# A change to a kernel

A Trainium2 kernel in raw Bass. Each change is traced through the code before it is run; then its result is given, and at the end why.

## The inputs

The reference program's inputs, by name, type and shape:

~~~text
L0_attn_hidden_state: float32 [2, 512, 256]
L0_attn_ln_w: float32 [256]
L0_attn_ln_b: float32 [256]
L0_attn_Wk: float32 [256, 256]
L0_attn_Wv: float32 [256, 256]
L0_attn_Wr: float32 [256, 256]
L0_attn_Wo: float32 [256, 256]
L0_attn_mix_k: float32 [256]
L0_attn_mix_v: float32 [256]
L0_attn_mix_r: float32 [256]
L0_attn_time_decay: float32 [256]
L0_attn_current_token_weight: float32 [256]
L0_ffn_router_w: float32 [256, 16]
L0_ffn_router_b: float32 [16]
L0_ffn_expert_w: float32 [256, 256]
L0_ffn_expert_b: float32 [256]
L1_attn_Wq: float32 [256, 256]
L1_attn_Wk: float32 [256, 256]
L1_attn_Wv: float32 [256, 256]
L1_attn_Wb: float32 [256, 16]
L1_attn_Wo: float32 [256, 256]
L1_attn_conv_q: float32 [4]
L1_attn_conv_k: float32 [4]
L1_attn_conv_v: float32 [4]
L1_attn_onorm_w: float32 [16]
L1_ffn_w12: float32 [8, 256, 256]
L1_ffn_w3: float32 [8, 256, 128]
L1_ffn_router_w: float32 [8, 256]
L1_ffn_expert_bias: float32 [8]
L1_ffn_sw1: float32 [1024, 256]
L1_ffn_sw2: float32 [1024, 256]
L1_ffn_sw3: float32 [256, 1024]
~~~

## The kernel

This version passes the check below. Parts that the changes do not touch are left out, as marked.

~~~python
from contextlib import ExitStack
import concourse.bass as bass
from concourse import mybir
F32 = mybir.dt.float32
F32R = mybir.dt.float32r
U32 = mybir.dt.uint32
ALU = mybir.AluOpType
ACT = mybir.ActivationFunctionType
AX_X = mybir.AxisListType.X
P = 128
B, T, D = 2, 512, 256
N = B * T
NT = N // P
TB = T // P
C = D // P
LN_EPS = 1e-5
class Core:
# ... lines 18 to 21 left out
    def weights(self, ins):
# ... lines 23 to 43 left out
        for n, name in enumerate("qkv"):
# ... lines 45 to 65 left out
    def late_weights(self, ins):
# ... lines 67 to 83 left out
        self.ffn_loads = [
# ... lines 85 to 88 left out
            (self.w3, ins["L1_ffn_w3"].rearrange("e (c p) h -> p e c h", p=P)),
            (self.router[:], ins["L1_ffn_router_w"]),
# ... lines 91 to 97 stand in the diff
        for n in groups:
            if n >= len(banks):
                pe.wait_ge(self.sem("ffn_w_replaced"), n - len(banks) + 1)
            for i, tile in enumerate(self.all_tiles()[n]):
                last = self.nc.tensor.transpose(self.ps[:, banks[n % len(banks)], i * P:(i + 1) * P], tile,
                                                self.ident[:])
            last.then_inc(self.sem("ffn_w_turned"), 1)
    def keep_groups(self, act, groups, banks):
        for n in groups:
            act.wait_ge(self.sem("ffn_w_turned"), n + 1)
            self.nc.scalar.copy(four_tiles(self.all_tiles()[n]), self.ps[:, banks[n % len(banks)], :]
                                .rearrange("p (j i f) -> p j i f", j=2, i=2)).then_inc(self.sem("ffn_w_replaced"), 1)
# ... lines 110 to 118 left out
    def up_tiles(self, k):
        SH, a0, groups = self.SH, 4 * k, []
        for which in range(2):
            for c in range(C):
                cols = slice(c * P, (c + 1) * P)
                if a0 < SH:
                    groups.append([(self.sw1, self.sw2)[which][:, a, cols] for a in range(a0, a0 + 4)])
                else:
                    groups.append([self.w12[:, 2 * (a - SH) + which, cols] for a in range(a0, a0 + 4)])
        return groups
# ... lines 129 to 138 left out
    def masks(self, pool, order):
        g = self.nc.gpsimd
        link = chain(pool, order, self.pool_count)
# ... lines 142 to 172 left out
    def sem(self, name):
        if name not in self.named:
            self.named[name] = self.ctx.enter_context(self.nc.semaphore(name))
        return self.named[name]
    def sem_again(self, name, earlier):
        self.named[name] = self.named[earlier]
        return self.named[name]
# ... lines 180 to 184 left out
    def link(ins):
        count[0] += 1
        ins.then_inc(sem, 1)
        eng.wait_ge(sem, count[0])
# ... lines 189 to 191 left out
class Norm:
    def __init__(self, core, name="ln"):
# ... lines 194 to 200 left out
        self.sem, self.heads = core.sem, 0
# ... lines 202 to 206 left out
    def on_dve(self, dve, link, src, dst, ready=None, order=range(NT), arrived=lambda t: None):
        for t in order:
            arrived(t)
            last = self.tile_stats(src, t)
# ... lines 211 to 214 left out
    def shift_by_mean(self, tiles=slice(0, NT)):
        return self.nc.vector.scalar_tensor_tensor(self.shift[:, tiles], self.mv[:, tiles, 0], -1.0, self.inv[:, tiles],
                                                   ALU.mult, ALU.mult)
    def affine(self, src, dst, t):
        return self.nc.scalar.activation(dst[:, t], src[:, t], ACT.Identity, bias=self.shift[:, t:t + 1],
                                         scale=self.inv[:, t:t + 1])
    def head_on_act(self, act, eps, src, dst, tiles):
# ... lines 222 to 224 left out
        for t in tiles:
            self.affine(src, dst, t).then_inc(self.sem("head_on_act"), 1)
    def head_on_dve(self, dve, link):
        self.inverse_std(dve, link)
        self.shift_by_mean().then_inc(self.sem("head_inverse"), 1)
    def normalize_tile(self, src, dst, t):
        return self.nc.vector.tensor_scalar(dst[:, t, :], src[:, t, :], self.mv[:, t, 0:1], self.inv[:, t:t + 1],
                                            ALU.subtract, ALU.mult)
    def tile_stats(self, src, t):
        return self.nc.vector.bn_stats(self.stats[:, t, :], src[:, t, :])
# ... lines 235 to 238 left out
    def inverse_std(self, dve, link, tiles=slice(0, NT)):
# ... lines 240 to 250 left out
def time_mixing(core, ins):
    nc, sem, norm, x = core.nc, core.sem, core.norm, core.x
    KEY, VALUE, GATE, OUT = range(4)
    with ExitStack() as own:
        def sb(name, shape):
            return own.enter_context(nc.sbuf_tensor(name, shape, F32))
# ... lines 257 to 263 left out
        after_bonus = sb("after_bonus", [P, 2, C])
# ... lines 265 to 269 left out
        xl = sb("xl", [P, NT, D])
# ... lines 271 to 281 left out
        ec = w_nat[:].rearrange("p i c h -> p (i c h)").rearrange("p (c b t) -> p c b t", c=C, b=B)
        ed = xl[:].rearrange("p t d -> p (t d)").rearrange("p (c b t) -> p c b t", c=C, b=B)
# ... lines 284 to 290 stand in the diff
        vec_turned, vec_kept = sem("wkv_vec_turned"), sem("wkv_vec_kept")
        w_turned, w_kept = sem("wkv_w_turned"), sem("wkv_w_kept")
        xl_ready, xl_turned, xs_ready = sem("xl_ready"), sem("xl_turned"), sem("xs_ready")
        mix_ready, proj, k_kept, v_kept, r_kept = (sem("mix_ready"), sem("wkv_proj"), sem("wkv_k_kept"), sem("wkv_v_kept"),
# ... lines 295 to 297 left out
        scan_clipped, scan_exp, after_bonus_ready = sem("scan_clipped"), sem("scan_exp"), sem("after_bonus")
        rest_ready = sem("mix_rest")
        den_ready, den_inverse = sem("den_ready"), sem("den_log_then_inverse")
# ... lines 301 to 311 stand in the diff
                for t in range(0, NT, 2):
                    sp.dma_start(x[:, t:t + 2, :], tiles(hidden)[:, t:t + 2, :]).then_inc(x_in[t // 2], 16)
                for i, name in enumerate(["ln_w", "ln_b", "mix_k", "mix_v", "mix_r", "time_decay",
# ... lines 315 to 317 left out
                for i, name in enumerate(["Wk", "Wv", "Wr", "Wo"]):
# ... lines 319 to 324 left out
            def _(pool):
                made = sem("pool_made")
                nc.gpsimd.memset(core.ident[:], 0.0).then_inc(made, 1)
                pool.wait_ge(made, 1)
                nc.gpsimd.affine_select(out=core.ident[:], in_=core.ident[:], compare_op=ALU.not_equal, fill=1.0,
# ... lines 330 to 335 left out
                nc.gpsimd.memset(num[:, :, :, 0:1], 0.0).then_inc(made, 1)
                nc.gpsimd.memset(den[:, :, :, 0:1], 0.0).then_inc(made, 1)
# ... lines 338 to 345 stand in the diff
                pe.wait_ge(sem("pool_made"), 2)
                pe.wait_ge(vec_in, 7 * 16)
                nc.tensor.transpose(ps[:, 4, 0:7 * C], vec_rows[:], core.ident[0:7 * C, 0:7 * C]).then_inc(vec_turned, 1)
                def turn_weight(i):
                    pe.wait_ge(w_in[i], 16)
                    for h in range(C):
                        for o in range(C):
                            last = nc.tensor.transpose(ps[:, i, h * D + o * P:h * D + (o + 1) * P],
                                                       w_nat[:, i, o, h * P:(h + 1) * P], core.ident[:])
                    last.then_inc(w_turned, 1)
                def turn_rows(b):
                    for c in range(C):
                        for t in range(TB):
                            pe.wait_ge(xl_ready, b * TB + t + 1)
                            last = nc.tensor.transpose(ps[:, 4 + 2 * b + c, t * P:(t + 1) * P],
                                                       xl[:, b * TB + t, c * P:(c + 1) * P], core.ident[:])
# ... lines 362 to 371 left out
                def project(i, b):
                    pe.wait_ge(w_kept, 1 if i == KEY else 4)
                    folded = i == KEY or (i == VALUE and b == 0)
                    if folded:
                        pe.wait_ge(mix_ready, b + 1 if i == KEY else B + 1)
# ... lines 377 to 395 left out
                def add_rows(b):
                    for t in tiles_of[b][::2]:
                        nc.tensor.matmul(ps[:, t // 2, :], core.ident[:], xn[:, t:t + 2, :].rearrange("p t d -> p (t d)"),
                                         start=True, stop=False, skip_group_check=True)
                def project_out(b):
                    pe.wait_ge(rw_ready, b + 1)
                    for t in tiles_of[b]:
# ... lines 403 to 411 left out
                pe.wait_ge(core.f_in, core.f_in_total)
                for b in range(B):
# ... lines 414 to 426 stand in the diff
                def root(n, b):
                    act.wait_ge(var_half, n)
                    a(norm.std[:, half_of[b]], norm.mv[:, half_of[b], 1], ACT.Sqrt, bias=core.ln_eps[:]) \
# ... lines 430 to 474 left out
                def scan_factors(b):
                    act.wait_ge(after_bonus_ready, 1)
                    for c in range(C):
                        act.wait_ge(d_ready, C * b + c + 1)
                        a(ed[:, c, b], diff[:, c, b], ACT.Relu, scale=-1.0, bias=after_bonus[:, 0, c:c + 1]) \
                            .then_inc(scan_clipped, 1)
                        a(ec[:, c, b], diff[:, c, b], ACT.Relu, bias=after_bonus[:, 1, c:c + 1]) \
# ... lines 482 to 509 left out
                    invert(b)
                    gates(b)
                a(warm[:, 5:6], core.ln_eps[:], ACT.Sqrt)
# ... lines 513 to 523 stand in the diff
                V = nc.vector
                link = chain(dve, sem("dve_order"), core.dve_count)
                def stats(src, b):
                    for t in tiles_of[b]:
                        last = norm.tile_stats(src, t)
                    link(last)
                def gather(b):
                    for t in tiles_of[b]:
                        last = V.bn_aggr(norm.mv[:, t, :], norm.stats[:, t, :])
                    last.then_inc(var_half, 1)
                def inverse(dst, n, b):
                    dve.wait_ge(std_half, n)
                    link(V.reciprocal(dst[:, half_of[b]], norm.std[:, half_of[b]]))
                def second_variance(b):
                    own = half_of[b]
# ... lines 539 to 541 left out
                def both_norms(b):
                    own = half_of[b]
                    link(V.tensor_tensor(inv_both[:, own], inv_both[:, own], norm.inv[:, own], ALU.mult))
                    for t in tiles_of[b]:
                        V.tensor_scalar(xl[:, t, :], x[:, t, :], norm.mv[:, t, 0:1], inv_both[:, t:t + 1],
                                        ALU.subtract, ALU.mult).then_inc(xl_ready, 1)
                for t in tiles_of[0]:
# ... lines 549 to 551 left out
                for t in tiles_of[1]:
# ... lines 553 to 565 left out
                def mix_keys(b):
# ... lines 567 to 569 left out
                    last.then_inc(mix_ready, 1)
# ... lines 571 to 577 left out
                last.then_inc(mix_ready, 1)
                dve.wait_ge(decay_exp, 1)
                link(V.tensor_scalar(decay[:], decay[:], -1.0, None, ALU.mult))
                link(V.tensor_tensor(after_bonus[:, 0], vec[:, BONUS, :], decay[:], ALU.add))
                V.tensor_scalar(after_bonus[:, 1], after_bonus[:, 0], -1.0, None, ALU.mult) \
# ... lines 583 to 587 left out
                def weights(b):
# ... lines 589 to 593 left out
                    dve.wait_ge(mix_ready, B)
# ... lines 595 to 621 left out
                def out_stats(tiles_):
                    for t in tiles_:
                        dve.wait_ge(rw_proj, (t // 2 + 1) * 2)
                        last = norm.tile_stats(out_rows, t)
                    link(last)
# ... lines 627 to 634 left out
                gated(0)
                dividend(1)
# ... lines 637 to 658 stand in the diff
        self.outer, self.stage = ExitStack(), ExitStack()
        def place(stack, name, shape, dt=F32):
# ... lines 661 to 669 left out
def expert_choice(core, ins, places):
    nc, sem, norm, x, ps = core.nc, core.sem, core.norm, core.x, core.ps
    after = core.norm_after
    E = 16
    K = N // E
    QUARTERS, HALF, PAD = 4, 2, 32
# ... lines 676 to 682 stand in the diff
        return [(to[:, :, n * D:(n + 1) * D], core.w_qkv[:, n]) for n in range(3)] + [(to[:, :, 3 * D:], core.w_beta)]
    with ExitStack() as own:
        def sb(name, shape):
            return own.enter_context(nc.sbuf_tensor(name, shape, F32))
# ... lines 687 to 723 left out
        exp_in, exp_out, probs_ready = sem("exp_in"), sem("exp_out"), sem("probs_ready")
# ... lines 725 to 727 left out
        bias_made = core.pool_count[0] + 10
        masks_made = bias_made + 1 + QUARTERS
        with nc.Block() as block:
            @block.tensor
            def _(pe):
                def stay_warm(bank, count):
                    for _ in range(count):
                        nc.tensor.transpose(ps[:, bank, 0:P], core.ident[:], core.ident[:])
                stay_warm(LATE_BANKS[1], STAY_WARM[0])
                for b in range(B):
                    pe.wait_ge(xf_ready, (b + 1) * TB // 2)
                    pe.wait_ge(sem("head_on_act"), (b + 1) * TB // 2)
                    for c in range(C):
                        for t in range(TB):
                            last = nc.tensor.transpose(ps[:, 2 * b + c, t * P:(t + 1) * P],
                                                       xf[:, b * TB + t, c * P:(c + 1) * P], core.ident[:])
# ... lines 744 to 751 left out
                def experts(t):
                    for c in range(C):
                        nc.tensor.matmul(z[:, t], xf_t[:, c, t * P:(t + 1) * P], core.w_ec[:, c, 0:D],
                                         start=c == 0, stop=False)
                    nc.tensor.matmul(z[:, t], bias_rows[:], bias_r[:], start=False, stop=True) \
# ... lines 757 to 771 stand in the diff
                pe.wait_ge(ties_counted, 1)
                nc.tensor.matmul(ps[:, PICK_BANK, 0:1], to_quarters[:], wanted[:], start=True, stop=False)
                nc.tensor.matmul(ps[:, PICK_BANK, 0:1], minus_before[:], rank[:, HALF * P - 1:HALF * P],
                                 start=False, stop=True).then_inc(limit_and_g, 1)
                for n, (part, own) in enumerate(((over, core.own_strand), (tied, own_least))):
# ... lines 777 to 783 left out
                core.turn_groups(pe, core.turned_late[BEFORE_PICKS:], LATE_BANKS)
                stay_warm(PROB_BANK, STAY_WARM[1])
            @block.gpsimd
            def _(pool):
                link = chain(pool, sem("masks_order"), core.pool_count)
# ... lines 789 to 802 left out
                link(nc.gpsimd.tensor_copy(to_quarters[:].rearrange("p (q j) -> p q j", q=QUARTERS),
                                           core.ident[0:PAD, 0:PAD].unsqueeze(1).to_broadcast([PAD, QUARTERS, PAD])))
# ... lines 805 to 809 left out
            def _(act):
                after.head_on_act(act, core.ln_eps[:], x, xf, range(1, NT, 2))
# ... lines 812 to 814 left out
                act.wait_ge(core.w_in, core.w_in_total)
                for to, source in projections(0):
# ... lines 817 to 822 stand in the diff
                    for tile in pair:
                        nc.scalar.activation(xf[:, tile], z[:, tile], ACT.Identity, scale=1.0 / D,
# ... lines 825 to 828 left out
                    act.wait_ge(z_moments, done + 3)
                    for tile in pair:
# ... lines 831 to 837 stand in the diff
                    norm.affine(z, xf, t).then_inc(sem("tail_normed"), 1)
                core.keep_groups(act, core.turned_late[BEFORE_PICKS:], LATE_BANKS)
            @block.vector
            def _(dve):
                V = nc.vector
                link = chain(dve, sem("dve_order"), core.dve_count)
                after.head_on_dve(dve, link)
                for t in range(0, NT, 2):
                    after.normalize_tile(x, xf, t).then_inc(xf_ready, 1)
# ... lines 847 to 850 left out
                for n, ((to, source), (high, _)) in enumerate(zip(projections(1), projections(0))):
# ... lines 852 to 860 left out
                V.tensor_tensor(logits[:], logits[:], per_tile(low[:]), ALU.subtract).then_inc(exp_in, 1)
# ... lines 862 to 918 left out
                norm.shift_by_mean().then_inc(sem("tail_inverse"), 1)
                for t in range(NT):
                    dve.wait_ge(sem("tail_normed"), TB + t + 1)
                    link(V.tensor_tensor(x[:, t], x[:, t], xf[:, t], ALU.add))
                    last = after.tile_stats(x, t)
                link(last)
                link(after.gather_stats())
def delta_attention(core, ins, places):
    nc, sem, norm, x, ps, ident = core.nc, core.sem, core.norm, core.x, core.ps, core.ident
# ... lines 928 to 932 left out
    GROUPS = NCH // GROUP
    TAPS = 4
    STAY_WARM = 8
# ... lines 936 to 942 left out
    with outer:
# ... lines 944 to 958 left out
        KEYS, QUERIES = 1, 2
        def of(g, which):
            return 2 * g + which
# ... lines 962 to 976 left out
        with stage:
# ... lines 978 to 988 left out
            ROW_BANKS, QK_BANK, V_BANK, K_BANK, Q_BANK = (0, 1), 2, 3, 4, 5
# ... lines 990 to 1002 left out
            with nc.Block() as block:
# ... lines 1004 to 1010 left out
                def _(pe):
# ... lines 1012 to 1037 left out
                    def convolve(n):
                        j, m = n // GROUP, n % GROUP
                        bank = ROW_BANKS[n % 2]
# ... lines 1041 to 1070 left out
                    def turn(g, part):
                        bank, which = ((K_BANK, 1), (Q_BANK, 0))[part - KEYS]
# ... lines 1073 to 1081 left out
                    def stay_warm(count):
                        for _ in range(count):
                            nc.tensor.transpose(ps[:, V_BANK, 0:P], ident[:], ident[:])
# ... lines 1085 to 1186 left out
                def _(dve):
# ... lines 1188 to 1190 left out
                    def normalize(j):
                        core.norm_after.normalize_tile(x, xa, j).then_inc(xa_ready, 1)
# ... lines 1193 to 1273 left out
        minus_made, MINUS = sem("masks_order"), core.pool_count[0] + 1
# ... lines 1275 to 1278 left out
        ALONE, STAY_WARM = 4, 14
# ... lines 1280 to 1292 left out
        after = core.norm_after
        tiles_of = [[b * TB + g for b in range(B)] for g in range(GROUPS)]
# ... lines 1295 to 1301 left out
        terms_ready, READY_BEFORE = core.sem_again("terms_ready", "xl_ready"), NT + TB
        terms_summed, SUMMED_BEFORE = core.sem_again("terms_summed", "xn_ready"), NT
# ... lines 1304 to 1316 left out
        y_var, y_std, y_inverse, y_normed = sem("y_var"), sem("y_std"), sem("tail_inverse"), sem("tail_normed")
# ... lines 1318 to 1338 left out
        def summed_rows(run, start, stop, width):
            first, _, own, bank, at = run
# ... lines 1341 to 1349 left out
        with nc.Block() as block:
            @block.tensor
            def _(pe):
# ... lines 1353 to 1390 left out
                def stay_warm(count):
                    for _ in range(count):
                        nc.tensor.transpose(ps[:, TURN_BANKS[0], 0:P], ident[:], ident[:])
# ... lines 1394 to 1549 left out
            def _(act):
# ... lines 1551 to 1577 left out
                for which, part in enumerate((K_, V_)):
                    nc.scalar.copy(key_value[:, :, :, which], qkv[:, :, part - 1]).then_inc(pairs_ready, 1)
# ... lines 1580 to 1666 left out
            def _(pool):
# ... lines 1668 to 1676 left out
                g_.tensor_scalar(minus_ident, ident[:], -1.0, 0.0, ALU.mult, ALU.add).then_inc(minus_made, 1)
# ... lines 1678 to 1693 left out
            def _(dve):
# ... lines 1695 to 1794 left out
                def stats_y(g):
                    dve.wait_ge(wo_done, g + 1)
                    for b, t in enumerate(tiles_of[g]):
                        last = V.bn_stats(norm.stats[:, t, :], ps[:, OUT_BANKS[g], b * D:(b + 1) * D])
                    link(last)
                    for t in tiles_of[g]:
# ... lines 1801 to 1807 left out
                def add_y(g):
                    for b, t in enumerate(tiles_of[g]):
# ... lines 1810 to 1812 left out
                def stats_x(g):
                    if g < GROUPS - 1:
                        dve.wait_ge(zeroed, 2 + B * (g + 1))
                    for t in tiles_of[g]:
                        last = after.tile_stats(x, t)
                    link(last)
                    for t in tiles_of[g]:
                        last = V.bn_aggr(after.mv[:, t, :], after.stats[:, t, :])
# ... lines 1821 to 1849 left out
def expert_mixture(core, ins, out):
    nc, sem, norm, x, ps, ident = core.nc, core.sem, core.norm, core.x, core.ps, core.ident
    E = 8
    SH = core.SH
    HI, LO = 0, 1
    PRODUCTS = ((HI, HI), (HI, LO), (LO, HI))
    SLOTS = 2 * NT + E - 1
    STEPS, EARLY, LAG = B * SH, 9, 3
    ROW_PARTS = (0, 2, NT)
    RESULT_PARTS = ((0, 8), (8, 16), (16, 20), (20, SLOTS))
    with ExitStack() as own:
        def sb(name, shape, dt=F32):
            return own.enter_context(nc.sbuf_tensor(name, shape, dt))
# ... lines 1863 to 1882 left out
        tiles_of = sb("tiles_of_expert", [P, E])
# ... lines 1884 to 1895 left out
        both, upto_tile = (spare[:, P + k * NT * E:P + (k + 1) * NT * E].rearrange("p (e t) -> p e t", e=E)
                           for k in (2, 3))
# ... lines 1898 to 1904 left out
        after = core.norm_after
# ... lines 1906 to 1911 left out
        xm_hi_kept, xm_lo_kept, hidden_hi, hidden_lo = (sem("xm_hi_kept"), sem("xm_lo_kept"), sem("hidden_hi"),
                                                        sem("hidden_lo"))
        rows_kept = sem("routed_rows_kept")
# ... lines 1915 to 1922 left out
        def quad(k):
            tiles_, a0 = core.up_tiles(k), 4 * k
            groups_ = []
            for which in range(2):
                for c in range(C):
                    if a0 < SH:
                        places = [(gate_r, up_r)[which][:, part, c, a0:a0 + 4, :] for part in (HI, LO)]
                    else:
                        places = [routed_up[:, part, c, a0 - SH:a0 - SH + 4, which * P:(which + 1) * P]
                                  for part in (HI, LO)]
                    groups_.append((tiles_[C * which + c], [four(ap) for ap in places]))
# ... lines 1934 to 1940 left out
        groups = list(quads[0])
        for k in range(1, 4):
            groups += pairs[2 * k - 2] + quads[k] + pairs[2 * k - 1]
        groups += pairs[6] + pairs[7]
# ... lines 1945 to 1951 stand in the diff
        def shared(n):
            return n + 1 if n < EARLY else n + 1 + SLOTS
# ... lines 1954 to 1959 stand in the diff
        def turned_rows(j):
            return ps[:, j % 2, 0:D]
        def ups(n):
            return 2 * (n + 1) if n < EARLY else 2 * (n + 1) + SLOTS
        def up_tile(j):
            return 2 * EARLY + j + 1
        COMBINED = {STEPS - 4: (0, 1), STEPS - 3: (2, 3)}
        shares = core.stored[:, 0:2 * TB * P].rearrange("p (k t f) -> p k t f", k=2, t=TB)
        SHARES_STEP, SHARES_MADE = STEPS - 4, len(groups) + 2 * TB
        ROUTER, TURNED, KEPT_LO = 1, B * C, B * C + C
        Y_READY, HIDDEN_TURNED, X_SHIFTED = NT // 2, 2, 1
        with nc.Block() as block:
            @block.tensor
            def _(pe):
                for c in range(C):
                    last = nc.tensor.transpose(ps[:, 3, c * E:(c + 1) * E], core.router[:, c * P:(c + 1) * P],
                                               ident[0:E, 0:E])
                last.then_inc(xm_turned, 1)
                for b in range(B):
                    pe.wait_ge(xm_ready, (b + 1) * TB // 2)
                    pe.wait_ge(sem("head_on_act"), NT + (b + 1) * TB // 2)
                    for c in range(C):
                        if b and c:
                            pe.wait_ge(xm_kept, ROUTER)
                        for t in range(TB):
                            last = nc.tensor.transpose(ps[:, 2 * b + c, t * P:(t + 1) * P],
                                                       xm[:, b * TB + t, c * P:(c + 1) * P], ident[:])
                        last.then_inc(xm_turned, 1)
                def score():
                    for t in range(NT):
                        if t == 0:
                            pe.wait_ge(xm_kept, ROUTER + C)
                        if t == TB:
                            pe.wait_ge(xm_lo_kept, KEPT_LO)
# ... lines 1994 to 1997 left out
                def count():
                    pe.wait_ge(routed, CHOSEN)
                    for k, weights in enumerate((core.ones[:], upto_own)):
# ... lines 2001 to 2004 left out
                def up(n):
                    b, a = n // SH, n % SH
                    bank = up_bank(n)
# ... lines 2008 to 2017 stand in the diff
                            last = nc.tensor.matmul(ps[:, bank + which, :], w[:, wp, c, a, :],
# ... lines 2019 to 2024 stand in the diff
                    pe.wait_ge(*kept(pairs[a // 2][0]))
                    if n == 0:
                        pe.wait_ge(scores_kept, 1)
                    for t in range(TB):
                        for i, (wp, hp) in enumerate(PRODUCTS):
# ... lines 2030 to 2045 left out
                def own_experts(start, stop):
                    pe.wait_ge(routed, OWNED)
                    _, loaded = nc.values_load_multi_w_load_instructions(
                        owner[0:1, start:stop], engines=[mybir.EngineType.PE], min_val=0, max_val=E - 1,
                        skip_runtime_bounds_check_because="a count of comparisons, clamped to the last expert")
                    expert.update(zip(range(start, stop), loaded))
                def turn_rows(j):
                    if j in ROW_PARTS:
                        pe.wait_ge(rows_in[ROW_PARTS.index(j)], 16)
                    if j >= 2:
                        pe.wait_ge(xm_lo_kept, KEPT_LO + j - 1)
                    else:
                        pe.wait_ge(xm_ready, Y_READY + 2 * (j + 1))
                    for c in range(C):
                        last = nc.tensor.transpose(turned_rows(j)[:, c * P:(c + 1) * P], rows[:, j, c * P:(c + 1) * P],
                                                   ident[:])
                    last.then_inc(xm_turned, 1)
                def up_routed(j):
                    pe.wait_ge(xm_lo_kept, KEPT_LO + j + 1)
                    pe.wait_ge(prod_ready, tile(j - 2) if j >= 2 else shared(EARLY - 2 + j))
                    if j == 0:
                        pe.wait_ge(*kept(groups[-1]))
                    for i, (c, wp, xp) in enumerate((c, *parts) for c in range(C) for parts in PRODUCTS):
# ... lines 2069 to 2072 left out
                def turn_hidden(j):
                    pe.wait_ge(prod_ready, tile(j))
                    if j:
                        pe.wait_ge(hidden_lo, tile(j - 1))
                    nc.tensor.transpose(ps[:, 6, 0:P], routed_hidden[:, j % 3], ident[:]).then_inc(scores_done, 1)
                def down_routed(j):
                    pe.wait_ge(hidden_lo, tile(j))
                    if j:
                        pe.wait_ge(rows_kept, j)
                    for i, (wp, hp) in enumerate(PRODUCTS):
                        last = nc.tensor.matmul(ps[:, 7, 0:D], routed_t[j % 2][:, hp],
                                                routed_down[:, wp, bass.DynSlice(expert[j], 1), :], start=i == 0,
                                                stop=i == len(PRODUCTS) - 1)
                    last.then_inc(down_done, 1)
                for n in range(EARLY):
                    up(n)
                    if n == 0:
                        score()
                    if n == COUNT_STEP:
# ... lines 2092 to 2101 stand in the diff
                        turn_rows(j)
                    if 1 <= j <= SLOTS:
                        up_routed(j - 1)
                    if j >= 3:
                        turn_hidden(j - 3)
                    if j >= 4:
# ... lines 2108 to 2115 stand in the diff
                    if n - LAG == STEPS - 1:
                        combine(TB)
                        combine(TB + 1)
                    if n - LAG >= EARLY:
# ... lines 2120 to 2123 left out
            def _(act):
                a = nc.scalar.activation
                def high_weights(n):
                    nc.scalar.copy(groups[n][1][HI], four_tiles(groups[n][0])).then_inc(kept_act, 1)
                after.head_on_act(act, core.ln_eps[:], x, xm, range(1, NT, 2))
# ... lines 2129 to 2136 left out
                for c in range(C):
                    act.wait_ge(xm_lo_kept, c + 1)
# ... lines 2139 to 2161 left out
                def keep_rows(j):
                    act.wait_ge(down_done, tile(j))
                    nc.scalar.copy(rows[:, j], ps[:, 7, 0:D]).then_inc(rows_kept, 1)
                for n in range(EARLY):
# ... lines 2166 to 2176 left out
                high(EARLY - 1)
                for j in range(SLOTS + 4):
# ... lines 2179 to 2182 left out
                    if j == SLOTS + 2:
                        silu(EARLY)
# ... lines 2185 to 2188 left out
                for n in range(EARLY + 1, STEPS):
                    silu(n)
                    high(n - 1)
                    if n == SHARES_STEP:
                        act.wait_ge(results_out, 16 * (1 + len(RESULT_PARTS)))
                        for k in range(2):
                            for t in range(TB):
                                a(shares[:, k, t], ident[:], ACT.Copy, scale=share[:, k, TB + t:TB + t + 1]) \
# ... lines 2197 to 2205 left out
            def _(sp):
                sp.wait_ge(rows_out, 16 * 2 * NT)
                for part, start in enumerate(ROW_PARTS):
                    stop = (ROW_PARTS + (SLOTS,))[part + 1]
                    sp.wait_ge(*kept(quads[1][-1] if part < 2 else groups[-1]))
                    sp.dma_start(rows[:, start:stop], tiles(core.rows_dram)[:, start:stop, :]) \
                        .then_inc(rows_in[part], 16)
                for start, stop in RESULT_PARTS:
                    sp.wait_ge(rows_kept, stop)
# ... lines 2215 to 2222 left out
            def _(pool):
                link = chain(pool, sem("masks_order"), core.pool_count)
# ... lines 2225 to 2240 left out
            def _(dve):
                V = nc.vector
                link = chain(dve, sem("dve_order"), core.dve_count)
                after.head_on_dve(dve, link)
                for t in range(0, NT, 2):
                    after.normalize_tile(x, xm, t).then_inc(xm_ready, 1)
                def low_weights(n):
                    dve.wait_ge(kept_act, n + 1)
                    V.tensor_tensor(groups[n][1][LO], four_tiles(groups[n][0]), groups[n][1][HI], ALU.subtract) \
                        .then_inc(kept_dve, 1)
                for b in range(B):
                    for n in range(2 * b, 2 * b + 2):
                        low_weights(n)
                    for c in range(C):
                        dve.wait_ge(xm_hi_kept, C * b + c + 1)
                        V.tensor_tensor(xm_r[:, LO, c, b * T:(b + 1) * T], ps[:, C * b + c, :],
                                        xm_r[:, HI, c, b * T:(b + 1) * T], ALU.subtract).then_inc(xm_lo_kept, 1)
                for c in range(C):
                    V.tensor_copy(xm_t[:, c, T:], ps[:, C + c, :]).then_inc(xm_lo_kept, 1)
# ... lines 2260 to 2262 left out
                def choose():
# ... lines 2264 to 2276 left out
                    dve.wait_ge(sem("masks_order"), masks_made)
                    V.tensor_tensor(both.rearrange("p e t -> p t e"), first[:], second[:], ALU.add).then_inc(routed, 1)
                def place_tokens():
# ... lines 2280 to 2286 left out
                    link(V.tensor_reduce(tiles_of[:], weighed, AX_X, ALU.add))
                    link(V.tensor_tensor_scan(end[:], core.ones[:, 0:E], tiles_of[:], 0.0, ALU.mult, ALU.add))
                    link(V.tensor_tensor(tiles_of[:], end[:], tiles_of[:], ALU.subtract))
# ... lines 2290 to 2307 left out
                def product(n):
                    dve.wait_ge(silu_ready, shared(n))
                    dve.wait_ge(up_done, ups(n))
                    if n >= 4:
                        dve.wait_ge(hidden_lo, shared(n - 4))
                    V.tensor_tensor(hidden[:, n % 4, :], gated[:, n % 2, :], ps[:, up_bank(n) + 1, :], ALU.mult) \
                        .then_inc(prod_ready, 1)
                def low(n):
                    dve.wait_ge(hidden_hi, shared(n))
                    V.tensor_tensor(hidden_r[:, n % 2, LO, :], hidden[:, n % 4, :], hidden_r[:, n % 2, HI, :],
                                    ALU.subtract).then_inc(hidden_lo, 1)
                def low_rows(j):
                    dve.wait_ge(xm_hi_kept, TURNED + j + 1)
                    V.tensor_tensor(rows_t[j % 2][:, LO], turned_rows(j).rearrange("p (c f) -> p c f", c=C),
                                    rows_t[j % 2][:, HI], ALU.subtract).then_inc(xm_lo_kept, 1)
# ... lines 2323 to 2328 left out
                def low_routed(j):
                    dve.wait_ge(hidden_hi, tile(j))
                    V.tensor_tensor(routed_t[j % 2][:, LO], ps[:, 6, 0:P], routed_t[j % 2][:, HI], ALU.subtract) \
                        .then_inc(hidden_lo, 1)
# ... lines 2333 to 2345 left out
                def roots(b):
                    norm.inverse_std(dve, link, of_batch[b])
                    norm.shift_by_mean(of_batch[b]).then_inc(norm.var_ready, 1)
# ... lines 2349 to 2414 left out
        core = Core(nc, ctx)
        core.x = core.sb("x", [P, NT, D])
        core.ident = core.sb("ident", [P, P])
        core.ones = core.sb("ones", [P, P])
        core.ln_eps = core.sb("ln_eps", [P, 1])
        core.l2_eps = core.sb("l2_eps", [P, 1])
        core.ps = ctx.enter_context(nc.psum_tensor("ps", [P, 8, 512], F32))
        core.norm = Norm(core)
        core.norm_after = Norm(core, "ln_after")
        core.dve_count, core.pool_count = [0], [0]
# ... lines 2425 to 2453 left out
~~~

## The check

Each version is built for the chip and then run in the instruction-level simulator with its race detector on. The run must end, and the outputs must be finite and agree with the reference within bounds. A version can fail by a data race, a semaphore race, a deadlock, NaN or inf, wrong values, a read of memory that it has not written, or a refusal by the build. The simulator fills memory that was never written with NaN and refuses most reads of bytes that still belong to an earlier tile.

## Change 1, to the kernel above

~~~diff
--- before.py
+++ after.py
@@ -91,7 +91,7 @@
             (self.expert_bias[:], ins["L1_ffn_expert_bias"].partition_broadcast(P)),
         ]
         self.f_in_total = 16 * len(self.ffn_loads)
-        self.turned_early = (range(0, 2), range(2, 4), range(4, 6), range(6, 12))
+        self.turned_early = (range(0, 2), range(2, 4), range(4, 7), range(7, 12))
         self.turned_late = range(12, len(self.all_tiles()))
         self.turn_banks = range(4, 8)
     def turn_groups(self, pe, groups, banks):
@@ -284,7 +284,7 @@
         LN_W, LN_B, MIX_K, MIX_V, MIX_R, DECAY, BONUS = range(7)
         out_rows = core.ps[:, 0:4, :].rearrange("p a (s d) -> p (a s) d", s=2)
         BEFORE = -3.0e38
-        STAY_WARM = 18
+        WARM_PER_TILE = 5
         CAP = 40.0
         w_in, vec_in = [sem(f"wkv_w_in_{n}") for n in range(4)], sem("wkv_vec_in")
         x_in = [sem(f"x_in_{n}") for n in range(NT // 2)]
@@ -301,11 +301,14 @@
         rw_ready, rw_proj, xn_ready = sem("rw_ready"), sem("rw_proj"), sem("xn_ready")
         var_half, std_half = sem("ln_var_half"), sem("ln_std_half")
         tail_inverse, tail_normed = sem("tail_inverse"), sem("tail_normed")
+        tail_rows, ROWS_BEFORE = core.sem_again("tail_rows_done", "after_bonus"), 1
+        first_inverse, INVERSE_BEFORE = core.sem_again("first_tail_inverse", "mix_ready"), B + 1
         after = core.norm_after
         ps = core.ps
         hidden = ins["L0_attn_hidden_state"].rearrange("b t d -> (b t) d")
         tiles_of = [range(b * TB, (b + 1) * TB) for b in range(B)]
         half_of = [slice(b * TB, (b + 1) * TB) for b in range(B)]
+        added_by_pool = *tiles_of[0], TB + 1, TB + 3
         with nc.Block() as block:
             @block.sync
             def _(sp):
@@ -338,8 +341,11 @@
                 nc.gpsimd.memset(cap[:], CAP).then_inc(made, 1)
                 core.masks(pool, sem("masks_order"))
                 link = chain(pool, sem("masks_order"), core.pool_count)
-                for t in tiles_of[0]:
-                    pool.wait_ge(xl_ready, NT + t + 1)
+                for t in added_by_pool:
+                    if t < TB:
+                        pool.wait_ge(xl_ready, NT + t + 1)
+                    else:
+                        pool.wait_ge(tail_normed, t - TB + 1)
                     link(nc.gpsimd.tensor_tensor(x[:, t], x[:, t], xl[:, t], ALU.add))
             @block.tensor
             def _(pe):
@@ -414,13 +420,24 @@
                     pe.wait_ge(r_kept, C * (b + 1))
                     core.turn_groups(pe, core.turned_early[b], core.turn_banks)
                     project_out(b)
-                for groups in core.turned_early[B:]:
-                    core.turn_groups(pe, groups, core.turn_banks)
-                idle = core.turned_early[-1][-1]
+                def stay_warm(bank):
+                    for n in range(WARM_PER_TILE):
+                        nc.tensor.transpose(ps[:, bank, 0:P], core.ident[:], core.ident[:])
+                core.turn_groups(pe, core.turned_early[2], core.turn_banks)
+                idle = core.turned_early[3][0]
+                pe.wait_ge(sem("ffn_w_replaced"), idle - len(core.turn_banks) + 1)
+                for n in range(TB):
+                    pe.wait_ge(xl_ready, NT + n + 1)
+                    stay_warm(core.turn_banks[idle % len(core.turn_banks)])
+                for n in range(TB):
+                    pe.wait_ge(tail_normed, n + 1)
+                    stay_warm(core.turn_banks[idle % len(core.turn_banks)])
+                core.turn_groups(pe, core.turned_early[3], core.turn_banks)
+                idle = core.turned_early[3][0]
                 pe.wait_ge(sem("ffn_w_replaced"), idle + 1)
-                for n in range(STAY_WARM):
-                    nc.tensor.transpose(ps[:, core.turn_banks[idle % len(core.turn_banks)], 0:P], core.ident[:],
-                                        core.ident[:])
+                for n in range(2):
+                    pe.wait_ge(tail_rows, ROWS_BEFORE + NT - 2 + n)
+                    stay_warm(core.turn_banks[idle % len(core.turn_banks)])
             @block.scalar
             def _(act):
                 a = nc.scalar.activation
@@ -513,11 +530,15 @@
                 for groups in core.turned_early[:B]:
                     core.keep_groups(act, groups, core.turn_banks)
                 root(5, 0)
-                core.keep_groups(act, core.turned_early[2], core.turn_banks)
+                act.wait_ge(first_inverse, INVERSE_BEFORE + 1)
+                for t in tiles_of[0]:
+                    norm.affine(out_rows, xl, t).then_inc(xl_ready, 1)
+                core.keep_groups(act, core.turned_early[2][:1], core.turn_banks)
                 root(6, 1)
                 act.wait_ge(tail_inverse, 1)
                 for t in tiles_of[1]:
                     norm.affine(out_rows, xl, t).then_inc(tail_normed, 1)
+                core.keep_groups(act, core.turned_early[2][1:], core.turn_banks)
                 core.keep_groups(act, core.turned_early[3], core.turn_banks)
             @block.vector
             def _(dve):
@@ -637,22 +658,26 @@
                 gated(1)
                 out_stats(tiles_of[0])
                 gather(0)
-                out_stats(tiles_of[1][:2])
+                out_stats(tiles_of[1][:1])
                 inverse(norm.inv, 5, 0)
-                for t in tiles_of[0]:
-                    norm.normalize_tile(out_rows, xl, t).then_inc(xl_ready, 1)
-                out_stats(tiles_of[1][2:])
+                norm.shift_by_mean(half_of[0]).then_inc(first_inverse, 1)
+                out_stats(tiles_of[1][1:])
                 gather(1)
                 inverse(norm.inv, 6, 1)
                 norm.shift_by_mean(half_of[1]).then_inc(tail_inverse, 1)
-                for n, t in enumerate(tiles_of[0]):
-                    dve.wait_ge(sem("masks_order"), core.pool_count[0] - TB + n + 1)
-                    after.tile_stats(x, t)
+                def tail_stats(t):
+                    if t in added_by_pool:
+                        before = core.pool_count[0] - len(added_by_pool)
+                        dve.wait_ge(sem("masks_order"), before + added_by_pool.index(t) + 1)
+                    after.tile_stats(x, t).then_inc(tail_rows, 1)
+                for t in tiles_of[0]:
+                    tail_stats(t)
                 for t in tiles_of[1]:
-                    dve.wait_ge(tail_normed, t - TB + 1)
-                    link(V.tensor_tensor(x[:, t], x[:, t], xl[:, t], ALU.add))
-                    last = after.tile_stats(x, t)
-                link(last)
+                    if t not in added_by_pool:
+                        dve.wait_ge(tail_normed, t - TB + 1)
+                        link(V.tensor_tensor(x[:, t], x[:, t], xl[:, t], ALU.add))
+                    tail_stats(t)
+                dve.wait_ge(tail_rows, ROWS_BEFORE + NT)
                 link(after.gather_stats())
 class AttentionPlaces:
     def __init__(self, nc):
@@ -676,7 +701,7 @@
     LOGIT_BANK, PROB_BANK, PICK_BANK = 4, 5, 6
     LATE_BANKS = (4, 7)
     STAY_WARM = 21, 64
-    BEFORE_PICKS = 7
+    AT_LOGITS, BEFORE_PICKS = 2, 9
     w_hi_kept = core.sem("proj_w_high")
     def projections(part):
         to = places.w_r[:, part]
@@ -757,15 +782,16 @@
                         .then_inc(z_done, 1)
                 pe.wait_ge(sem("masks_order"), bias_made)
                 experts(0)
-                experts(1)
+                pe.wait_ge(exp_in, 1)
+                core.turn_groups(pe, core.turned_late[:AT_LOGITS], LATE_BANKS)
                 pe.wait_ge(probs_ready, 1)
                 for half in range(HALF):
                     last = nc.tensor.transpose(probs_t[:, half * P:(half + 1) * P],
                                                probs[:, half].rearrange("p q e -> p (q e)"), core.ident[:])
                 last.then_inc(probs_turned, 1)
-                for t in range(2, NT):
+                for t in range(1, NT):
                     experts(t)
-                for n in range(BEFORE_PICKS):
+                for n in range(AT_LOGITS, BEFORE_PICKS):
                     core.turn_groups(pe, core.turned_late[n:n + 1], LATE_BANKS)
                     stay_warm(PICK_BANK, 2)
                 pe.wait_ge(sem("masks_order"), masks_made)
@@ -817,6 +843,7 @@
                     nc.scalar.copy(to, source).then_inc(w_hi_kept, 1)
                 act.wait_ge(exp_in, 1)
                 nc.scalar.activation(raised[:], logits[:], ACT.Exp).then_inc(exp_out, 1)
+                core.keep_groups(act, core.turned_late[:AT_LOGITS], LATE_BANKS)
                 for t in range(0, NT, 2):
                     pair, done = (t, t + 1), 5 * t // 2
                     act.wait_ge(z_done, t + 2)
@@ -831,7 +858,7 @@
                         nc.scalar.activation(xf[:, tile], z[:, tile], ACT.Square, scale=1.0 / D ** 0.5,
                                              bias=centre[:, tile:tile + 1], accum_out=norm.mv[:, tile, 1:2]) \
                             .then_inc(z_moments, 1)
-                core.keep_groups(act, core.turned_late[0:BEFORE_PICKS], LATE_BANKS)
+                core.keep_groups(act, core.turned_late[AT_LOGITS:BEFORE_PICKS], LATE_BANKS)
                 norm.on_act(act, core.ln_eps[:])
                 act.wait_ge(sem("tail_inverse"), 2)
                 for t in range(NT):
@@ -1945,7 +1972,7 @@
         masks_made = core.pool_count[0] + 2
         def kept(group):
             return kept_dve, [g is group for g in groups].index(True) + 1
-        COUNT_STEP, PLACE_STEP, WEIGH_STEP = 1, 1, 5
+        COUNT_STEP, PLACE_STEP, WEIGH_STEP, LOAD_STEPS = 1, 1, 5, (5, 6, 7)
         def groups_of(step):
             start = AHEAD + sum(PER_STEP[:step])
             return range(start, start + PER_STEP[step]) if step < len(PER_STEP) else ()
@@ -1954,6 +1981,8 @@
         def tile(j):
             return EARLY + j + 1
         def up_bank(n):
+            if n > EARLY and (n - EARLY) % 2:
+                return 0
             return 4 + 2 * ((n - EARLY) % 2)
         def summed(t):
             return ps[:, t // 2, t % 2 * D:(t % 2 + 1) * D]
@@ -2008,10 +2037,10 @@
                     pe.wait_ge(xm_lo_kept, C * (b + 1))
                     if n >= 2:
                         pe.wait_ge(prod_ready, shared(n - 2))
-                    if n in (EARLY, EARLY + 1):
+                    if n == EARLY:
                         pe.wait_ge(prod_ready, tile(SLOTS - 1))
-                        pe.wait_ge(hidden_lo, tile(SLOTS - 1) if n > EARLY else 1)
-                        pe.wait_ge(rows_kept, SLOTS if n > EARLY else 1)
+                    if n == EARLY + 1:
+                        pe.wait_ge(xm_lo_kept, KEPT_LO + SLOTS)
                     for which, w in enumerate((gate_r, up_r)):
                         pe.wait_ge(*kept(quads[a // 4][C * which + C - 1]))
                         for i, (c, wp, xp) in enumerate((c, *parts) for c in range(C) for parts in PRODUCTS):
@@ -2019,6 +2048,8 @@
                                                     xm_r[:, xp, c, b * T:(b + 1) * T], start=i == 0,
                                                     stop=i == C * len(PRODUCTS) - 1)
                         last.then_inc(up_done, 1)
+                        if n == EARLY + 1:
+                            down_routed(SLOTS - 2 + which)
                 def down(n):
                     b, a = n // SH, n % SH
                     pe.wait_ge(hidden_lo, shared(n))
@@ -2092,10 +2123,10 @@
                         count()
                     if n >= LAG:
                         down(n - LAG)
+                    if n in LOAD_STEPS:
+                        own_experts(8 * LOAD_STEPS.index(n), min(8 * LOAD_STEPS.index(n) + 8, SLOTS))
                 for n in range(EARLY - LAG, EARLY - 1):
                     down(n)
-                for start in range(0, SLOTS, 8):
-                    own_experts(start, min(start + 8, SLOTS))
                 down(EARLY - 1)
                 for j in range(SLOTS + 2):
                     if j < SLOTS:
@@ -2108,8 +2139,6 @@
                         down_routed(j - 4)
                 up(EARLY)
                 turn_hidden(SLOTS - 1)
-                down_routed(SLOTS - 2)
-                down_routed(SLOTS - 1)
                 for n in range(EARLY + 1, STEPS + LAG):
                     if n < STEPS:
                         up(n)
~~~

### Trace

Step 1. The hunks, in order.
- `turned_early`: group 6 moves to the third range, giving 4..6 and 7..11. The banks are `range(4, 8)`.
- Constants: `STAY_WARM` goes and `WARM_PER_TILE = 5` comes.
- `tail_rows` reuses `after_bonus` (base 1). `first_inverse` reuses `mix_ready` (base 3). `added_by_pool` = 0..3, 5, 7.
- Pool: six adds on `x`, the last two waiting on `tail_normed`.
- PE in time_mixing: warm transposes between the turns of groups 4..6 and 7..11, then more at the end.
- ACT: writes `xl` tiles 0..3 and keeps group 4, then tiles 4..7, then groups 5, 6 and 7..11.
- DVE: `shift_by_mean(half_of[0])`, and `tail_stats` replaces the old tail.
- expert_choice: `AT_LOGITS = 2`. Groups 12 and 13 turn after `exp_in`, and `experts(1)` moves later.
- expert_mixture: `own_experts` moves into steps 5, 6, 7. `up_bank` gives 0 for n = 10, 12, ... only where (n-9) is odd. `down_routed` of the last two slots moves into `up(EARLY + 1)`.

Step 2. Semaphore bases. The printed increments of `mix_ready` are one per `mix_keys(b)` and one more `last.then_inc(mix_ready, 1)`, so 3 = B+1. ACT waits for 4, which only `norm.shift_by_mean(half_of[0]).then_inc(first_inverse, 1)` supplies. The older waits, 1..3, are met earlier by the same DVE. `after_bonus` stands at 1 and `tail_rows` ends at 9, matching `ROWS_BEFORE + NT`. Both bases agree.

Step 3. Can the new ACT order deadlock? ACT keeps groups 0..3 and runs root 5. DVE does `gather(0)`, then stats of tile 4 (`rw_proj` 6, from `project_out`), then the inverse and the shift. ACT then writes tiles 0..3, raising `xl_ready` from 8 to 12. It keeps group 4 at `ffn_w_turned` 5. PE turned group 4 under `ffn_w_replaced` 1, group 5 under 2 and group 6 under 3, all supplied by groups 0..2. Root 6, `tail_inverse` and four `tail_normed` follow, and PE waits for these before it turns group 7. ACT asks for group 7 (`turned` 8) only after `tail_normed` 4. No cycle appears.

Step 4. Pool and DVE tail. Pool waits `xl_ready` 9..12, then `tail_normed` 2 for t = 5 and 4 for t = 7. DVE's index for t = 5 is 4 and for t = 7 is 5, so it waits for before+5 and before+6. Tiles 4 and 6 wait for `tail_normed` 1 and 3 and are linked before their stats. Each `x` tile has one adder, and its stats wait for that adder. Pool's operands are all in SBUF, so its lack of a PSUM port is not touched. This part is ordered.

Step 5. First warm stretch. `idle = core.turned_early[3][0]` is 7 and the wait is for `ffn_w_replaced` 7-4+1 = 4, so group 3 is kept. Its bank is `turn_banks[3]` = 7. Groups 4, 5, 6 lie in banks 4, 5, 6. Warm transposes write bank 7, columns 0..127, which no unread group holds. That stretch is sound.

Step 6. Second turn, by hand with banks 4 + n % 4:
- n = 7: waits for 4, bank 7.
- n = 8: waits for 5, bank 4.
- n = 9: waits for 6, bank 5.
- n = 10: waits for 7, bank 6.
- n = 11: waits for 8, bank 7 again.

The range has five groups over four banks, so group 11 takes the bank of group 7.

Step 7. The last warm stretch then reads `idle = core.turned_early[3][0]`, again 7, and `pe.wait_ge(sem("ffn_w_replaced"), idle + 1)`, that is 8. This says group 7 was copied out of bank 7. But n = 11 already waited for 8, so the wait adds nothing. `stay_warm(core.turn_banks[7 % 4])` writes `ps[:, 7, 0:P]`, the place of tile i = 0 of group 11. The line it replaces took `[-1][-1]` = 11 and waited for 12.

Step 8. Does another wait protect group 11? The only others are `pe.wait_ge(tail_rows, ROWS_BEFORE + NT - 2 + n)`, for 7 and 8. DVE raises those after the stats of tiles 5 and 6, which depend on `masks_order` and on `tail_normed` up to 3. ACT raised `tail_normed` before its copies of groups 5..11. DVE's tail waits on none of those copies. ACT's read of group 11, `act.wait_ge(ffn_w_turned, 12)` then `scalar.copy` from bank 7, gates only on the turn and raises `ffn_w_replaced` to 12, which nobody waits for here. ACT copy and PE transpose are on different engines, on the same bytes, with no path either way. The PSUM page also makes simultaneous access of a bank and quadrant by two engines a collision. On timing, ACT has seven copies left while DVE has a few tile adds, so the overwrite can land first and put identity into one weight tile. The ordering fault is there on every schedule.

Step 9. expert_choice, briefly. Groups 12 and 13 go to banks 4 and 7, waiting for `ffn_w_replaced` 11 and 12. Bank 4 is `LOGIT_BANK`; `exp_in` comes from the DVE subtraction of `low` from `logits`, after the logits are formed. ACT does `Exp` first, then keeps the two groups, and PE turned them before waiting for `probs_ready`, so no cycle. `experts(1)` comes before ACT's `z_done` 2 needs anything else from PE.

Step 10. expert_mixture. `up(10)` writes banks 0 and 1, last used by `turned_rows` (j % 2). `xm_lo_kept` at `KEPT_LO + SLOTS` covers DVE's low pass of the last slot, which itself follows ACT's high copy. Later odd-offset steps reuse those banks behind `prod_ready` of n-2. The lines of `combine`, and DVE's place among steps 5..7 for `owner`, are left out, so whether they fit is unsettled. They come in a later block in any case.

Step 11. Weighing. The deciding fault is in the first layer: the closing warm transposes write bank 7 over group 11 with only `ffn_w_replaced` 8 awaited, where 12 marks that group copied. It is certain as an unordered write and read, and it precedes any wrong value it may cause. The forecast is a data race on PSUM bank 7 between PE and ACT.

Verdict before the run: it fails with a data race (chance of passing: 4 in 100).

### Result

The version failed with a data race.

~~~text
PsumBankConflict: PSUM bank conflict (core 0): Activation READ(ps) and the earlier PE WRITE(ps) both use PSUM bank 7, partitions 0-31, and nothing orders them: the earlier instruction is PE instruction #187 and engine Activation is only synchronized with PE instructions through #177.
Prior Instruction I-522 :  PE Matmult out=[dt.float32@ps_set+3584:[[4096, 128], [1, 128]]] in=[dt.float32@ident_set:[[128, 128], [1, 128]], dt.float32@ident_set:[[128, 128], [1, 128]]] start_tensor_calc=True stop_tensor_calc=True is_transpose=True tile_size=(128, 128) tile_position=(0, 0) 
Current Instruction I-666 : ACT TensorCopy wait:S[ffn_w_turned]>=12 out=[dt.float32@stored_set+4480:[[12288, 128], [512, 4], [1, 128]]] in=[dt.float32@ps_set+3584:[[4096, 128], [1, 512]]]  update:S[ffn_w_replaced]++1
~~~

## Trying a fix

Step 7 found it. Instruction #187, I-522, is a closing warm transpose at ps+3584, bank 7; I-666 waits for `ffn_w_turned` 12, so it copies group 11. The wait for 8 covers only group 7. The repair must await 12 before bank 7 is overwritten.

~~~diff
--- before.py
+++ after.py
@@ -434,5 +434,5 @@
                     stay_warm(core.turn_banks[idle % len(core.turn_banks)])
                 core.turn_groups(pe, core.turned_early[3], core.turn_banks)
-                idle = core.turned_early[3][0]
+                idle = core.turned_early[3][-1]
                 pe.wait_ge(sem("ffn_w_replaced"), idle + 1)
                 for n in range(2):
~~~

With `idle` 11 the wait becomes `ffn_w_replaced` 12, which ACT raises after its copy of group 11, and the bank stays 7. ACT needs nothing further from PE once group 11 is turned, so no cycle arises. The first warm stretch already has its bank free. The remaining risk is a second fault behind this one, above all banks 0 and 1 in `up_bank` beside the left-out lines of `combine`. Chance of passing: 77 in 100.

The patched version passed the check.

The pass confirms that no unordered access remains in bank 7 under the check; the patched version was not run on a chip. The patch cures the fault, since 12 is exactly the count that frees bank 7. It gives up the warm transposes that could run while ACT still copies groups 9..11. By the printed counts, bank 4 with a wait for 9, which counts the copy of group 8, would keep them. The pass did not test the bank 0 hunk alone.

## Why change 1 failed

The rule is that a bank and quadrant of PSUM which another engine has still to read may be overwritten only when something, such as a wait or a chain of waits, orders the overwrite after that read. The Trainium skill's PSUM page asks for this guard by bank and quadrant. Before the change `[-1][-1]` gave 11 and a wait for 12. On a chip the fault can do harm (not run): overlap is a `PSUM_COLLISION` with wrong reads, and an earlier overwrite leaves identity in a weight tile.

The trace in hindsight. The forecast was right. Steps 7 and 8 decided it, and both hold.

Step 8's "seven copies left" counts groups 5..11 from the last `tail_normed`. By the time `ffn_w_replaced` is 8 and the closing warm transposes may start, at most four remain, groups 8..11; the order stays open.

Step 10's "last used by `turned_rows`" rests on left-out lines, since `summed` also names banks 0 to 3 and `combine` is not printed. Its open doubts on `combine` and `owner` are settled for the check by the patched version, which keeps those lines and passes.

To carry over. When a change alters which group indexes a scratch PSUM bank, compute the bank and the awaited count for that index and check that no later group in the same rotation has been written there and not yet copied out.
